# A change to a kernel

A Trainium2 kernel in raw Bass. Each change is traced through the code before it is run; then its result is given, and at the end why.

## The inputs

From the reference program:

~~~python
kernel_name = 'mk_cond_resid_d2_seqx_r4_6b2098'
_drawn_inputs = setup_inputs
def setup_inputs(seed: int=0):
    np.random.seed(seed)
    _w = jnp.asarray
    def _rec_inputs():
        import jax
        import jax.numpy as jnp
        _rk = jax.random.key(seed)
        x = -0.0003929 + 0.9999 * jax.random.normal(jax.random.fold_in(_rk, 1), (128, 64, 256), jnp.float32)
        _lenS = 64 - jax.random.randint(jax.random.fold_in(_rk, 7), (128,), 0, max(1, 64 // 4) + 1, jnp.int32)
        _lenS2 = 64 - jax.random.randint(jax.random.fold_in(_rk, 8), (128,), 0, max(1, 64 // 4) + 1, jnp.int32)
        itok_B_0_2 = jax.random.randint(jax.random.fold_in(_rk, 11), (128,), 0, 3, jnp.int32)
        condB_zX = jax.random.uniform(jax.random.fold_in(_rk, 12), (128,), jnp.float32, 0.0, 0.983423)
        condB_zY = jax.random.uniform(jax.random.fold_in(_rk, 13), (128,), jnp.float32, 0.0, 0.979075)
        condB_zR = jax.random.uniform(jax.random.fold_in(_rk, 14), (128,), jnp.float32, 0.0, 0.9968)
        return (x, itok_B_0_2, condB_zX, condB_zY, condB_zR)
    x, itok_B_0_2, condB_zX, condB_zY, condB_zR = _rec_inputs()
    def _L0_cond_setup():
        import jax, jax.numpy as jnp
        import numpy as np
        B, S, D, F, E = (8, 512, 256, 1024, 5)
        def _dense(x, wi_, wo_):
            return jax.nn.relu(x @ wi_) @ wo_
        key = jax.random.key(seed)
        ks = jax.random.split(key, 9)
        sc = 0.02
        return {'hidden_states': jax.random.normal(ks[0], (B, S, D), jnp.float32), 'type_label': jax.random.randint(ks[1], (B,), 0, E, jnp.int32), 'wi': jax.random.normal(ks[2], (E, D, F), jnp.float32) * sc, 'wo': jax.random.normal(ks[3], (E, F, D), jnp.float32) * sc, 'swi': jax.random.normal(ks[4], (2, D, F), jnp.float32) * sc, 'swo': jax.random.normal(ks[5], (2, F, D), jnp.float32) * sc, 'g1': jax.random.normal(ks[6], (3 * D, D), jnp.float32) * sc, 'g2': jax.random.normal(ks[7], (D, 3), jnp.float32) * sc}
    _L0_cond_all = _L0_cond_setup()
    _L0_cond_in = {k: v for k, v in _L0_cond_all.items() if k in ('wi', 'wo', 'swi', 'swo', 'g1', 'g2')}
    del _L0_cond_all
    def _L1_cond_setup():
        import jax, jax.numpy as jnp
        import numpy as np
        key = jax.random.key(seed)
        k1, k2, k3, k4 = jax.random.split(key, 4)
        B, H, W = (64, 256, 256)
        return {'y': jax.random.uniform(k1, (B, H, W), dtype=jnp.float32), 'zX': jax.random.uniform(k2, (B, 1), dtype=jnp.float32), 'zY': jax.random.uniform(k3, (B, 1), dtype=jnp.float32), 'zR': jax.random.uniform(k4, (B, 1), dtype=jnp.float32), 'dx': 1, 'dy': 1}
    _L1_cond_all = _L1_cond_setup()
    _L1_cond_in = {k: v for k, v in _L1_cond_all.items() if k in ()}
    del _L1_cond_all
    return {'x': x, 'itok_B_0_2': itok_B_0_2, 'condB_zX': condB_zX, 'condB_zY': condB_zY, 'condB_zR': condB_zR, 'L0_cond_wi': _L0_cond_in['wi'], 'L0_cond_wo': _L0_cond_in['wo'], 'L0_cond_swi': _L0_cond_in['swi'], 'L0_cond_swo': _L0_cond_in['swo'], 'L0_cond_g1': _L0_cond_in['g1'], 'L0_cond_g2': _L0_cond_in['g2']}
def setup_inputs(seed=0):
    import zlib
    import numpy as np
    out = dict(_drawn_inputs(seed))
    spreads = {}
    factors = {'L0_cond_g1': 8.0, 'L0_cond_g2': 8.0}
    for name, (base, spread) in spreads.items():
        noise = np.random.default_rng([zlib.crc32(name.encode()), seed]).standard_normal(out[name].shape)
        drawn = base * np.exp(spread * noise) if base else spread * noise
        out[name] = jnp.asarray(drawn.astype(out[name].dtype))
    for name, factor in factors.items():
        out[name] = (out[name] * factor).astype(out[name].dtype)
    return out
~~~

## The kernel

This version passes the check below. Parts that the changes do not touch are left out, as marked.

~~~python
from contextlib import ExitStack
import concourse.bass as bass
from concourse import mybir
F32 = mybir.dt.float32
F32R = mybir.dt.float32r
I32 = mybir.dt.int32
ALU = mybir.AluOpType
ACT = mybir.ActivationFunctionType
AX_X = mybir.AxisListType.X
NS, S, D, F, E = 128, 64, 256, 1024, 5
NC = F // 128
NBIG, NSMALL, NTINY = 13, 5, 4
NU = NBIG + NSMALL + NTINY
NSLOT = 8 * NBIG + 4 * NSMALL + 2 * NTINY
UNIT_ORDER = "BBTBBSBTBSBBTBSBSBTBSB"
UNIT_SIZE = {"B": 8, "S": 4, "T": 2}
SLOT_BASE = {"B": 0, "S": 8 * NBIG, "T": 8 * NBIG + 4 * NSMALL}
UNITS = [(SLOT_BASE[_k] + UNIT_SIZE[_k] * UNIT_ORDER[:_i].count(_k), UNIT_SIZE[_k]) for _i, _k in enumerate(UNIT_ORDER)]
NT = NS // 8
HRING = 3
NH = 4
LAG = 2
ROWS_AT = 4
WARM = 8
LAST_ORDER = (0, 3, 1, 2)
PRE, EXP, SH = "pre", "exp", "sh"
PASSES = ([(PRE, i) for i in range(2)] + [(EXP, u) for u in range(NU)] +
          [(SH, 2 * t + b) for t in range(NT) for b in range(2)])
FIRST = 2 + NU
NP = len(PASSES)
CHUNKS = [(n, c) for n in range(NP) for c in range(NC)]
G = len(CHUNKS)
def width(n):
    kind, i = PASSES[n]
    return 128 if kind == PRE else 512 if kind == SH else S * UNITS[i][1]
def blocks(n):
    return width(n) // 128
def tile_of(n):
    kind, i = PASSES[n]
    return 0 if kind == PRE else 1 + i if kind == EXP else 1 + NU + i // 2
def block_order(n):
    return LAST_ORDER if n == NP - 1 else range(blocks(n))
ACC = {}
for _n in range(NP):
    for _j in block_order(_n):
        ACC[_n, _j] = len(ACC) + 1
def acc_before(n, j):
    return max([ACC[m, j] for m in range(n) if (m, j) in ACC], default=0)
def tile_parts(n, c):
    if n == 1 and c in (4, 5):
        return [(1, c - 4)]
    return [(2, c // 6)] if n == 2 and c in (3, 6) else []
T_ORDER = ["counts"]
# ... lines 54 to 67 left out
T_AT = {key: i + 1 for i, key in enumerate(T_ORDER)}
XT_ORDER = [key for key in T_ORDER if isinstance(key, tuple)]
XT_AT = {key: i + 1 for i, key in enumerate(XT_ORDER)}
def next_tile(n, c):
    if c != (3 if n < FIRST - 1 else 4) or n < 3 or n >= NP - 2 or (n >= FIRST and PASSES[n][1] % 2 == 0):
        return None
    return tile_of(n) + 1
XZ_AT = {}
for _n, _c in CHUNKS:
    if next_tile(_n, _c) is not None:
        XZ_AT[next_tile(_n, _c)] = len(XZ_AT) + 1
LAST_PASS = {tile_of(n): n for n in range(NP)}
FIRST_CUTS = {(0, 4): [(0, 0)], (0, 5): [(0, 2)], (0, 6): [(0, 1)], (0, 7): [(0, 3)], (1, 3): [(2, 0)], (1, 6): [(2, 2)],
# ... lines 81 to 95 left out
def low_parts_at(n, c):
    if n < 2:
        return cuts_at(n, c)
    return cuts_at(n, c - 1) if c else cuts_at(n - 1, NC - 1) if n > 2 else []
CUT_ORDER = [k for n, c in CHUNKS for k in cuts_at(n, c)]
CUT_HI = {k: i + 1 for i, k in enumerate(CUT_ORDER)}
CUT_LO = CUT_HI
def slots_of(u):
    return UNITS[u]
class Tally:
    def __init__(self, sem):
        self.sem = sem
        self.n = 0
    def up(self, k=1):
        self.n += k
        return self.sem, k
def cond_resid_program(nc, x, itok, zx, zy, zr, wi, wo, swi, swo, g1, g2, out):
    eo_d = nc.dram_tensor("eo_scratch", (NS + NSLOT, S, D), F32, kind="Internal").ap()
    ctx = ExitStack()
    with ctx:
        def sb(name, shape, dt=F32, c=ctx):
            return c.enter_context(nc.sbuf_tensor(name, shape, dt))
        def sem(name):
            return ctx.enter_context(nc.semaphore(name))
        SWH = [sb(f"swh{i}", [128, 2, F], F32R) for i in range(2)]
        SWL = [sb(f"swl{i}", [128, 2, F], F32R) for i in range(2)]
        SWO = [sb(f"swo{i}", [128, NC, 2 * D], F32R) for i in range(2)]
        HH = sb("hh", [128, NH, 512], F32R)
        HL = sb("hl", [128, NH, 512], F32R)
        XH = [sb(f"xh{i}", [128, 1024], F32R) for i in range(2)]
        XL = [sb(f"xl{i}", [128, 1024], F32R) for i in range(2)]
        XF = sb("xf", [128, 2, 128])
        XS = [sb(f"xs{i}", [128, 4, D]) for i in range(2)]
        EO = [sb(f"eo{i}", [128, 4, D]) for i in range(2)]
        XZ = sb("xz", [128, 1024])
        HF = XZ[:, 0:512].rearrange("p (g n) -> p g n", g=NH)
# ... lines 132 to 134 left out
        ones = sb("ones", [128, 128])
        rowi = sb("rowi", [128, NSLOT])
        b8 = sb("b8", [128, 128])
        outdef = sb("outdef", [1, NSLOT])
        pid = sb("pid", [128, 3], I32)
        pidf = sb("pidf", [128, 3])
# ... lines 141 to 148 left out
        picked = sb("picked", [128, 7])
        msel = sb("msel", [128, NSLOT])
        rowf = sb("rowf", [1, 2, NSLOT])
        tab = sb("tab", [1, 3, NSLOT], I32)
        gT = sb("gT", [128, 6, 128])
        g2s = sb("g2s", [128, 2, 3])
        sm = sb("sm", [128, 12])
        vals = sb("vals", [128, 6])
        WB = sb("wb", [128, 6, NT])
        NZ = sb("nz", [128, NT])
        C2 = sb("c2", [128, NT])
        with ExitStack() as early:
            EWH = [sb(f"ewh{i}", [128, 2, F], F32R, early) for i in range(2)]
            EWL = [sb(f"ewl{i}", [128, 2, F], F32R, early) for i in range(2)]
            EWO = [sb(f"ewo{i}", [128, NC, 2 * D], F32R, early) for i in range(2)]
            RW = [sb(f"rw{i}", [128, 1024], F32, early) for i in range(4)]
        EI = [sb(f"ei{i}", [128, 4, D]) for i in range(2)]
        Y = [sb(f"y{i}", [128, 6, D]) for i in range(2)]
        SS = sb("ss", [128, 4, D])
        QQ = sb("qq", [128, 4, D])
        OT = [sb(f"ot{i}", [128, 4, D]) for i in range(2)]
# ... lines 170 to 175 left out
        hbank = [ctx.enter_context(nc.psum_tensor(f"hbank{i}", [128, 512], F32)) for i in range(HRING)]
        tbank = ctx.enter_context(nc.psum_tensor("tbank", [128, 512], F32))
        acc = [ctx.enter_context(nc.psum_tensor(f"acc{i}", [128, 512], F32)) for i in range(4)]
# ... lines 179 to 181 left out
        h_used = sem("h_used")
        acc_done = sem("acc_done")
        acc_hi = sem("acc_hi")
        acc_free = sem("acc_free")
        t_prod = sem("t_prod")
        t_hi = sem("t_hi")
        t_free = sem("t_free")
        x0_prod = sem("x0_prod")
        x0_done = sem("x0_done")
        w_in = [[sem(f"w_in{i}{p}") for p in range(4)] for i in range(2)]
        u_in = [sem(f"u_in{p}") for p in range(4)]
        w_hi = sem("w_hi")
        w_lo = sem("w_lo")
        xb_in = [sem(f"xb_in{i}") for i in range(2)]
        xz_done = sem("xz_done")
        xt_hi = sem("xt_hi")
        xt_lo = sem("xt_lo")
        x_in = [sem(f"x_in{i}") for i in range(2)]
        eo_out = [sem(f"eo_out{i}") for i in range(2)]
        last_out = sem("last_out")
        dve_seq = sem("dve_seq")
        quad = sem("quad")
        gate_exp = sem("gate_exp")
        consts = sem("consts")
        lapx = sem("lapx")
        itok_in = sem("itok_in")
        z_in = sem("z_in")
        g_in = sem("g_in")
        e0_in = sem("e0_in")
        ei_in = [sem(f"ei_in{i}") for i in range(2)]
        halo_in = [sem(f"halo_in{i}") for i in range(2)]
        o_out = [sem(f"o_out{i}") for i in range(2)]
        XB = RW[0:2]
        def unit_cols(a, k, w):
            return a[:, 0:2 * w].rearrange("p (g k n) -> p g k n", g=2, k=2)[:, :, k, :]
        def unit_rows(u, b, g):
            k = slots_of(u)[1]
            if k == 2:
                return slice(64 * g + 32 * b, 64 * g + 32 * b + 32), slice(0, 1)
            return slice(32 * (b % 4), 32 * (b % 4) + 32), slice(b // 4, 4, 2) if k == 8 else slice(0, 2)
        def tile_cols(a, k):
            return a[:].rearrange("p (j k n) -> p j k n", j=4, k=2)[:, :, k, :]
        def col(a):
            return a.rearrange("(p a) -> p a", a=1)
        def weights(n):
            kind, i = PASSES[n]
            if kind == EXP:
                return EWH[i % 2], EWL[i % 2], EWO[i % 2]
            return SWH[i % 2], SWL[i % 2], SWO[i % 2]
        def weight_set(n):
            kind, i = PASSES[n]
            return 2 + i if kind == EXP else i % 2
        def raw(ws, p):
            flat = (QQ, OT[0], EO[1], EO[0])[p][:].rearrange("q j d -> q (j d)") if ws == 1 else RW[p][:]
            return flat.rearrange("q (k f) -> q k f", k=2) if p < 2 else flat.rearrange("q (c d) -> q c d", c=4)
        def cut_parts(ws, p):
            wh, wl, woc = weights(ws)
            if p < 2:
                return wh[:, :, p * 512:(p + 1) * 512], wl[:, :, p * 512:(p + 1) * 512]
            cs = slice((p - 2) * 4, (p - 1) * 4)
            return woc[:, cs, 0:D], woc[:, cs, D:2 * D]
        def cut_done(ws, p):
            return w_lo, CUT_LO[ws, p]
        def piece_src(a, b, p):
            return a[:, :, p * 512:(p + 1) * 512] if p < 2 else b[:, (p - 2) * 4:(p - 1) * 4, :]
        def h_free(g):
            n, c = CHUNKS[g]
            if c == NC - 1:
                return acc_done, ACC[n, list(block_order(n))[-1]]
            return h_used, g + 1 - n
        def inner(t):
            return Y[t % 2][:, 1:5, :]
        def out_rows(a, t):
            return a[8 * t:8 * t + 8, :, :].rearrange("b (p j) d -> (b p) (j d)", j=4)
        x_slot = [0, 0]
        X_VAL = {}
        for tile in range(1 + NU + NT):
            x_slot[tile % 2] += 16 * (slots_of(tile - 1)[1] * (1 if tile <= 2 else 4) if 1 <= tile <= NU else 1)
            X_VAL[tile] = x_slot[tile % 2]
        def stores(u):
            return [(b, g) for b in range(slots_of(u)[1]) for g in ((0, 1) if slots_of(u)[1] == 2 else (None,))]
        def store_ends(u, b, g, v):
            ps, js = unit_rows(u, b, g or 0)
            to = eo_d[bass.ds(v, 1), :, :].rearrange("a (r g) d -> (a r) g d", g=2)
            return to if g is None else to[:, g:g + 1, :], EO[u % 2][ps, js, :]
        st_slot = [0, 0]
        ST_VAL = {}
        for u in range(NU):
            st_slot[u % 2] += 16 * len(stores(u)) // (2 if u == NU - 1 else 1)
            ST_VAL[u] = st_slot[u % 2]
        AT = {}
        block = ctx.enter_context(nc.Block())
        @block.vector
        def _(e):
            V = Tally(dve_seq)
            def T(i):
                return tmp[:, i:i + 1]
            e.memset(cols[:, 1:2], 1.0).then_inc(*V.up())
# ... lines 280 to 298 left out
            AT["oneh"] = V.n
            e.wait_ge(t_prod, T_AT["counts"])
            e.tensor_copy(ci[:, 4, :], tbank[:, 0:E]).then_inc(*V.up())
            e.wait_ge(dve_seq, V.n)
            e.tensor_scalar(ci[:, 5, :], tbank[:, E:2 * E], 1.0, None, ALU.add).then_inc(t_free, 1)
            e.wait_ge(x0_prod, 1)
            e.tensor_copy(XF[:].rearrange("p k n -> p (k n)"), acc[1][:, 0:256]).then_inc(x0_done, 1)
            e.wait_ge(t_free, T_AT["counts"])
            for a in range(3):
                e.tensor_scalar(ci[:, a, :], ci[:, 5, :], 3 - a, None, ALU.logical_shift_right).then_inc(*V.up())
# ... lines 309 to 316 left out
            def first_units():
# ... lines 318 to 328 left out
                e.tensor_scalar(T(4), T(3), 4.0, None, ALU.mult).then_inc(*V.up())
                e.tensor_scalar(alone, alone, -1.0, float(NSLOT // 2 - 1), ALU.mult, ALU.add).then_inc(*V.up())
                e.wait_ge(dve_seq, V.n)
                e.tensor_scalar(base, tbl[:, 12, :], T(4), None, ALU.add).then_inc(*V.up())
# ... lines 333 to 340 left out
            def own_pair():
                e.wait_ge(dve_seq, V.n)
                e.scalar_tensor_tensor(T(5), my_base, pair, my_alone, ALU.add, ALU.subtract).then_inc(*V.up())
                e.scalar_tensor_tensor(T(6), pair, my_big, my_shift, ALU.is_lt, ALU.mult).then_inc(*V.up())
                e.scalar_tensor_tensor(T(7), pair, -2.0, rank, ALU.mult, ALU.add).then_inc(*V.up())
                e.wait_ge(dve_seq, V.n)
                e.scalar_tensor_tensor(T(8), pair, my_small, T(5), ALU.is_lt, ALU.mult).then_inc(*V.up())
                e.wait_ge(dve_seq, V.n)
                e.scalar_tensor_tensor(T(9), T(8), T(6), my_alone, ALU.add, ALU.add).then_inc(*V.up())
            def own_slot():
                e.wait_ge(dve_seq, V.n)
                e.scalar_tensor_tensor(T(10), T(9), 2.0, T(7), ALU.mult, ALU.add).then_inc(*V.up())
                e.wait_ge(dve_seq, V.n)
                e.tensor_scalar(msel[:], rowi[:], T(10), None, ALU.is_equal).then_inc(*V.up())
                AT["msel"] = V.n
            def slot_table():
                e.wait_ge(t_prod, T_AT["rows"])
                e.tensor_copy(rowf[:].rearrange("p a n -> p (a n)"), tbank[0:1, 0:2 * NSLOT]).then_inc(*V.up())
                e.tensor_copy(tab[:, 2, :], tbank[0:1, 2 * NSLOT:3 * NSLOT]).then_inc(t_free, 1)
                e.wait_ge(dve_seq, V.n)
                e.tensor_copy(tab[:, 0, :], rowf[:, 0, :]).then_inc(*V.up())
                AT["samples"] = V.n
                e.wait_ge(consts, 7)
                e.scalar_tensor_tensor(rowf[:, 1, :], rowf[:, 1, :], 0.5, outdef[:],
                                       ALU.is_lt, ALU.mult).then_inc(*V.up())
                e.wait_ge(dve_seq, V.n)
                e.tensor_tensor(tab[:, 1, :], rowf[:, 0, :], rowf[:, 1, :], ALU.add).then_inc(*V.up())
                AT["targets"] = V.n
            def tile_low(tile, k):
                e.wait_ge(t_hi, XT_AT[tile, k])
                e.tensor_tensor(unit_cols(XL[tile % 2], k, 512), tbank[:].rearrange("p (g n) -> p g n", g=2),
                                unit_cols(XH[tile % 2], k, 512).bitcast(F32), ALU.subtract).then_inc(t_free, 1)
            def turn_tile(tile):
                if XZ_AT[tile] > 1:
                    e.wait_ge(xt_lo, XZ_AT[tile] - 1)
                if tile <= NU:
                    w = S * UNITS[tile - 1][1]
                    e.wait_ge(x_in[tile % 2], X_VAL[tile])
                    e.transpose(XZ[:, 0:2 * w], XS[tile % 2][:].rearrange("p j d -> p (j d)")[:, 0:2 * w]) \
                        .then_inc(xz_done, 1)
                    return
                t = tile - 1 - NU
                e.wait_ge(xb_in[t % 2], 256 * (t // 2 + 1))
                e.transpose(XZ[:], XB[t % 2][:]).then_inc(xz_done, 1)
            def tile_low_whole(tile):
                w = width(LAST_PASS[tile])
                e.wait_ge(xt_hi, XZ_AT[tile])
                e.tensor_tensor(XL[tile % 2][:, 0:2 * w], XZ[:, 0:2 * w], XH[tile % 2][:, 0:2 * w].bitcast(F32),
                                ALU.subtract).then_inc(xt_lo, 1)
            def gate_masks():
                e.tensor_scalar(mask16[:], rowi[:, 0:NT], pidf[:, 2:3], None, ALU.is_equal).then_inc(*V.up())
                e.tensor_scalar(selb[:], b8[:], pidf[:, 1:2], None, ALU.is_equal).then_inc(*V.up())
                e.wait_ge(z_in, 48)
                e.wait_ge(dve_seq, V.n)
                for a in range(3, 6):
                    e.tensor_scalar(wx[:, a, :], mask16[:], vals[:, a:a + 1], None, ALU.mult).then_inc(*V.up())
            def gate_softmax():
                e.wait_ge(t_prod, T_AT["logits"])
                e.tensor_copy(sm[:, 0:3], tbank[:, 0:3]).then_inc(t_free, 1)
                e.wait_ge(t_free, T_AT["logits"])
                e.tensor_reduce(sm[:, 3:4], sm[:, 0:3], AX_X, ALU.max).then_inc(*V.up())
                e.wait_ge(dve_seq, V.n)
# ... lines 403 to 414 left out
            def gate_spread():
                e.wait_ge(t_prod, T_AT["spread"])
                e.tensor_copy(WB[:].rearrange("p a t -> p (a t)"), tbank[:, 0:6 * NT]).then_inc(t_free, 1)
                e.wait_ge(t_free, T_AT["spread"])
                e.tensor_scalar(NZ[:], WB[:, 5, :], -1.0, None, ALU.mult).then_inc(*V.up())
                e.tensor_tensor(C2[:], WB[:, 3, :], WB[:, 4, :], ALU.add).then_inc(*V.up())
                e.wait_ge(dve_seq, V.n)
                e.tensor_scalar(C2[:], C2[:], -2.0, 1.0, ALU.mult, ALU.add).then_inc(*V.up())
                e.wait_ge(dve_seq, V.n)
                e.tensor_tensor(C2[:], C2[:], WB[:, 5, :], ALU.add).then_inc(*V.up())
                AT["wb"] = V.n
# ... lines 426 to 438 left out
            def evacuate(n):
                kind, i = PASSES[n]
                if kind == PRE:
                    e.wait_ge(acc_done, ACC[n, 0])
                    e.tensor_copy(S01[:, i, :], acc[0][:, 0:D]).then_inc(acc_free, 1)
                    return
                for j in block_order(n):
                    e.wait_ge(acc_hi, ACC[n, j] - 2)
                    if kind == EXP:
                        dst = EO[i % 2][:, j, :]
                        e.tensor_tensor(dst, acc[j][:, D:2 * D], dst, ALU.add).then_inc(acc_free, 1)
                    else:
                        t, b = i // 2, i % 2
                        dst = EO[b][:, j, :]
                        e.scalar_tensor_tensor(dst, acc[j][:, D:2 * D], WB[:, 1 + b, t:t + 1], dst,
                                               ALU.mult, ALU.add).then_inc(acc_free, 1)
                    if n == NP - 1:
                        y = inner(NT - 1)[:, j, :]
                        e.wait_ge(acc_free, ACC[n, j])
                        e.wait_ge(dve_seq, V.n)
                        e.tensor_tensor(y, y, EO[1][:, j, :], ALU.add).then_inc(*V.up())
                        AT["last", j] = V.n
            def cut_low(ws, p):
                hi, lo = cut_parts(ws, p)
                if (ws, p) == (3, 0):
                    e.wait_ge(*cut_done(1, 1))
                e.wait_ge(w_hi, CUT_HI[ws, p])
                e.tensor_tensor(lo, raw(ws, p), hi.bitcast(F32), ALU.subtract).then_inc(w_lo, 1)
            def residual(t):
                tile = 1 + NU + t
                e.wait_ge(ei_in[t % 2], 16 * (t // 2 + 1))
                e.wait_ge(x_in[tile % 2], X_VAL[tile])
                e.wait_ge(dve_seq, V.n)
                e.scalar_tensor_tensor(inner(t), EI[t % 2][:], WB[:, 0, t:t + 1], XS[tile % 2][:],
                                       ALU.mult, ALU.add).then_inc(*V.up())
                AT["residual", t] = V.n
            def add_shared(t, b):
                n = FIRST + 2 * t + b
                e.wait_ge(acc_free, ACC[n, 3])
                e.wait_ge(dve_seq, V.n)
                e.tensor_tensor(inner(t), inner(t), EO[b][:], ALU.add).then_inc(*V.up())
                AT["shared", t, b] = V.n
            def lap_x(t):
                y = inner(t)
                e.wait_ge(dve_seq, V.n)
                e.tensor_tensor(SS[:, :, 1:D - 1], y[:, :, 0:D - 2], y[:, :, 2:D], ALU.add).then_inc(*V.up())
                e.tensor_scalar(SS[:, :, 0:D:D - 1], y[:, :, 1:D:D - 3], 2.0, None, ALU.mult).then_inc(*V.up())
            def react(t):
                e.wait_ge(quad, t + 1)
                e.wait_ge(dve_seq, V.n)
                e.tensor_tensor(QQ[:], QQ[:], inner(t), ALU.mult).then_inc(*V.up())
            def add_x(t):
                e.wait_ge(dve_seq, V.n)
                e.scalar_tensor_tensor(QQ[:], SS[:], WB[:, 3, t:t + 1], QQ[:], ALU.mult,
                                       ALU.add).then_inc(*V.up())
            def lap_y(t):
                y = Y[t % 2]
                e.wait_ge(halo_in[t % 2], 96 * (t // 2 + 1))
                e.wait_ge(dve_seq, V.n)
                e.tensor_tensor(SS[:], y[:, 0:4, :], y[:, 2:6, :], ALU.add).then_inc(*V.up())
            def result(t):
                if t >= 2:
                    e.wait_ge(o_out[t % 2], 16 * (t // 2))
                e.wait_ge(dve_seq, V.n)
                e.scalar_tensor_tensor(OT[t % 2][:], SS[:], WB[:, 4, t:t + 1], QQ[:], ALU.mult,
                                       ALU.add).then_inc(*V.up())
                AT["result", t] = V.n
# ... lines 506 to 522 left out
            for g in range(G + LAG):
# ... lines 524 to 533 left out
                if (n, c) == (2, 2):
                    e.wait_ge(t_prod, T_AT["gate s"])
                    e.tensor_copy(gT[:, 2:6, :].rearrange("p a n -> p (a n)"), tbank[:]).then_inc(t_free, 1)
                if (n, c) == (FIRST, 3):
                    gate_masks()
                if (n, c) == (FIRST, 6):
                    e.wait_ge(t_prod, T_AT["gate e"])
                    e.tensor_copy(gT[:, 0:2, :].rearrange("p a n -> p (a n)"), tbank[:, 0:256]).then_inc(t_free, 1)
                if (n, c) == (FIRST, 7):
                    e.wait_ge(t_prod, T_AT["hidden"])
                    e.tensor_scalar(z1[:].rearrange("p a n -> p (a n)"), tbank[:, 0:256], 0.0, None,
                                    ALU.max).then_inc(t_free, 1)
# ... lines 546 to 583 left out
        def _(e):
# ... lines 585 to 589 left out
            e.matmul(tbank[:, 0:E], ltri[:], oneh[:], start=True, stop=True)
            e.matmul(tbank[:, E:2 * E], ones[:], oneh[:], start=True, stop=True).then_inc(t_prod, 1)
            e.wait_ge(consts, 5)
            e.wait_ge(x_in[0], X_VAL[0])
            e.transpose(acc[1][:, 0:128], XS[0][:, 0, 0:128], ident[:])
            e.transpose(acc[1][:, 128:256], XS[0][:, 0, 128:256], ident[:]).then_inc(x0_prod, 1)
            def slot_rows():
                e.wait_ge(t_free, T_AT["rows"] - 1)
                e.wait_ge(dve_seq, AT["msel"])
                for a in range(2):
                    e.matmul(tbank[0:1, a * NSLOT:(a + 1) * NSLOT], cols[:, a:a + 1], msel[:], start=True, stop=True)
                e.matmul(tbank[0:1, 2 * NSLOT:3 * NSLOT], cols[:, 2:3], msel[:], start=True,
                         stop=True).then_inc(t_prod, 1)
            def transposes(tile, k):
                src = XS[tile % 2]
                e.wait_ge(t_free, T_AT[tile, k] - 1)
                e.wait_ge(x_in[tile % 2], X_VAL[tile])
                for j in range(3):
                    e.transpose(tbank[:, j * 128:(j + 1) * 128], src[:, j, k * 128:(k + 1) * 128], ident[:])
                e.transpose(tbank[:, 384:512], src[:, 3, k * 128:(k + 1) * 128], ident[:]).then_inc(t_prod, 1)
            def gate_hidden():
                e.wait_ge(t_free, T_AT["hidden"] - 1)
                e.wait_ge(g_in, 32)
                for m in range(2):
                    for k in range(6):
                        i = e.matmul(tbank[:, m * 128:(m + 1) * 128], g1s[:, k, m * 128:(m + 1) * 128], gT[:, k, :],
                                     start=(k == 0), stop=(k == 5))
                i.then_inc(t_prod, 1)
            def first_product(g):
                n, c = CHUNKS[g]
# ... lines 620 to 634 left out
                if PASSES[n][0] == EXP:
                    xh, xl = ([unit_cols(a[tile % 2], k, w) for k in range(2)] for a in (XH, XL))
                    to = bank[:, 0:w].rearrange("p (g n) -> p g n", g=2)
                    if c == 0 and tile <= 2:
                        e.wait_ge(t_free, T_AT[tile, 1])
                    elif c == 0:
                        e.wait_ge(xt_lo, XZ_AT[tile])
                else:
                    xh, xl = ([tile_cols(a[tile % 2], k) for k in range(2)] for a in (XH, XL))
                    to = bank[:].rearrange("p (j n) -> p j n", j=4)
                    if c == 0:
                        e.wait_ge(xt_lo, XZ_AT[tile])
                if c % 4 == 0:
                    e.wait_ge(*cut_done(weight_set(n), c // 4))
# ... lines 649 to 654 left out
            def second_product(g):
# ... lines 656 to 658 left out
                if PASSES[n][0] == PRE:
                    if c == 0 and n > 0:
                        e.wait_ge(acc_free, acc_before(n, 0))
                    if c % 4 == 0:
                        e.wait_ge(w_in[n][2 + c // 4], 16)
# ... lines 664 to 670 left out
                for j in order:
                    js = slice(j * 128, (j + 1) * 128)
                    if c == 0 and acc_before(n, j):
                        e.wait_ge(acc_free, acc_before(n, j))
                    e.matmul(acc[j][:, 0:2 * D], HH[:, g % NH, js], woc[:, c, :], start=(c == 0), stop=False)
                    m = e.matmul(acc[j][:, D:2 * D], HL[:, g % NH, js], woc[:, c, 0:D], start=False, stop=last)
# ... lines 677 to 680 left out
            for g in range(G + LAG):
# ... lines 682 to 687 left out
                if (n, c) == (2, 2):
                    e.wait_ge(t_free, T_AT["gate s"] - 1)
                    e.wait_ge(acc_free, ACC[1, 0])
                    for a in range(2):
                        for k in range(2):
                            i = e.transpose(tbank[:, (2 * a + k) * 128:(2 * a + k + 1) * 128],
                                            S01[:, a, k * 128:(k + 1) * 128], ident[:])
                    i.then_inc(t_prod, 1)
                if (n, c) == (FIRST, 6):
                    e.wait_ge(t_free, T_AT["gate e"] - 1)
                    e.wait_ge(e0_in, 16)
                    e.transpose(tbank[:, 0:128], E0[:, 0:128], ident[:])
                    e.transpose(tbank[:, 128:256], E0[:, 128:256], ident[:]).then_inc(t_prod, 1)
                if (n, c) == (FIRST, 7):
                    gate_hidden()
                if (n, c) == (FIRST + 1, 0):
                    e.wait_ge(t_free, T_AT["logits"] - 1)
                    e.matmul(tbank[:, 0:3], z1[:, 0, :], g2s[:, 0, :], start=True, stop=False)
                    e.matmul(tbank[:, 0:3], z1[:, 1, :], g2s[:, 1, :], start=False, stop=True).then_inc(t_prod, 1)
                if (n, c) == (FIRST + 1, 1):
                    e.wait_ge(t_free, T_AT["spread"] - 1)
                    e.wait_ge(dve_seq, AT["gates"])
                    e.matmul(tbank[:, 0:6 * NT], selb[:], wx[:].rearrange("p a t -> p (a t)"), start=True,
                             stop=True).then_inc(t_prod, 1)
                if g < G:
                    first_product(g)
# ... lines 714 to 716 left out
        def _(e):
            regs = [e.alloc_register(f"first{k}") for k in range(4)]
            e.dma_start(itk[:], col(itok)).then_inc(itok_in, 16)
            def tile_high(tile, k):
                e.wait_ge(t_prod, T_AT[tile, k])
                e.activation(unit_cols(XH[tile % 2], k, 512), tbank[:].rearrange("p (g n) -> p g n", g=2),
                             ACT.Copy).then_inc(t_hi, 1)
            def tile_high_whole(tile):
                w = width(LAST_PASS[tile])
                e.wait_ge(xz_done, XZ_AT[tile])
                e.wait_ge(h_prod, (LAST_PASS[tile - 2] + 1) * NC)
                e.activation(XH[tile % 2][:, 0:2 * w], XZ[:, 0:2 * w], ACT.Copy).then_inc(xt_hi, 1)
            def hidden_high(g):
                n, c = CHUNKS[g]
                w = width(n)
                e.wait_ge(h_prod, g + 1)
                if g >= 2 * NC + NH:
                    e.wait_ge(*h_free(g - NH))
                e.activation(HH[:, g % NH, 0:w], hbank[g % HRING][:, 0:w], ACT.Relu).then_inc(h_hi, 1)
            def evacuate(n):
                kind, i = PASSES[n]
                for j in block_order(n):
                    if kind == EXP:
                        if j == 0 and i < 2:
                            e.wait_ge(*cut_done(1, 3 - i))
                        if j == 0 and i >= 2:
                            e.wait_ge(eo_out[i % 2], ST_VAL[i - 2])
                        e.wait_ge(acc_done, ACC[n, j])
                        e.activation(EO[i % 2][:, j, :], acc[j][:, 0:D], ACT.Copy).then_inc(acc_hi, 1)
                        continue
                    t, b = i // 2, i % 2
                    if j == 0 and t == 0:
                        e.wait_ge(eo_out[b], ST_VAL[NU - 1 if (NU - 1) % 2 == b else NU - 2])
                        e.wait_ge(last_out, 8 * slots_of(NU - 1)[1])
                        e.wait_ge(t_free, T_AT["spread"])
                    if j == 0 and t >= 1:
                        e.wait_ge(dve_seq, AT["shared", t - 1, b])
                    e.wait_ge(acc_done, ACC[n, j])
                    e.activation(EO[b][:, j, :], acc[j][:, 0:D], ACT.Copy,
                                 scale=WB[:, 1 + b, t:t + 1]).then_inc(acc_hi, 1)
            def cut_high(ws, p):
                if ws < 2:
                    e.wait_ge(w_in[ws][p], 16)
                else:
                    e.wait_ge(u_in[p], 16 * (ws - 1))
                    if ws >= 4:
                        e.wait_ge(acc_done, ACC[ws - 2, blocks(ws - 2) - 1])
                e.activation(cut_parts(ws, p)[0], raw(ws, p), ACT.Copy).then_inc(w_hi, 1)
            def first_samples():
                e.wait_ge(t_free, T_AT["rows"])
                e.wait_ge(dve_seq, AT["samples"])
                for b in range(1, 8, 2):
                    e.reg_load(regs[b // 2], tab[0:1, 0, b:b + 1])
                    v = e.snap(regs[b // 2], min_val=0, max_val=NS - 1)
                    ps, js = unit_rows(0, b, 0)
                    e.dma_start(XS[1][ps, js, :], x[bass.ds(v, 1), :, :].rearrange("a (r g) d -> (a r) g d", g=2)) \
                        .then_inc(x_in[1], 16)
            def quadratic(t):
                e.wait_ge(dve_seq, AT["shared", t, 1])
                if t == 0:
                    e.wait_ge(dve_seq, AT["wb"])
                if t >= 1:
                    e.wait_ge(dve_seq, AT["result", t - 1])
                e.activation(QQ[:], inner(t), ACT.Identity, scale=NZ[:, t:t + 1], bias=C2[:, t:t + 1]).then_inc(quad, 1)
# ... lines 781 to 808 left out
        def _(e):
            reg = e.alloc_register("expert")
            e.iota(pid[:, 0:1], [[1, 1]], base=0, channel_multiplier=1).then_inc(consts, 1)
            e.memset(ones[:], 1.0).then_inc(consts, 1)
            e.iota(rowi[:], [[1, NSLOT]], base=0, channel_multiplier=0,
                   allow_small_or_imprecise_dtypes=True).then_inc(consts, 1)
            e.wait_ge(consts, 3)
# ... lines 816 to 819 left out
            e.iota(b8[:], [[1, 8], [0, 16]], base=0, channel_multiplier=0,
                   allow_small_or_imprecise_dtypes=True).then_inc(consts, 1)
            e.iota(outdef[:], [[1, NSLOT]], base=NS, channel_multiplier=0,
                   allow_small_or_imprecise_dtypes=True).then_inc(consts, 1)
            def load_unit(u, pieces):
                ws = 2 + u
                e.reg_load(reg, tab[0:1, 2, slots_of(u)[0]:slots_of(u)[0] + 1])
                v = e.snap(reg, min_val=0, max_val=E - 1)
                a = wi[bass.ds(v, 1), :, :].rearrange("a (k p) f -> p (a k) f", p=128)
                b = wo[bass.ds(v, 1), :, :].rearrange("a (c p) d -> p (a c) d", p=128)
                for p in pieces:
                    e.wait_ge(*cut_done(0 if ws == 2 else ws - 1, p))
                    if ws == 2:
                        if p:
                            e.wait_ge(x_in[1], X_VAL[1])
                        g = 3 if p in (0, 2) else 7
                        if p < 2:
                            e.wait_ge(h_prod, g + 1)
                        else:
                            e.wait_ge(*h_free(g))
                    e.dma_start(raw(ws, p), piece_src(a, b, p)).then_inc(u_in[p], 16)
            e.wait_ge(t_free, T_AT["rows"])
            e.wait_ge(dve_seq, AT["samples"])
            load_unit(0, (0, 2, 1))
            load_unit(0, (3,))
            targets = [e.alloc_register(f"target{k}") for k in range(4)]
            def store_unit(u, part=1):
                s0, k = slots_of(u)
                e.wait_ge(acc_free, ACC[2 + u, blocks(2 + u) - 1])
                for i, (b, g) in enumerate(stores(u)[::part]):
                    e.reg_load(targets[i % 4], tab[0:1, 1, s0 + b:s0 + b + 1])
                    v = e.snap(targets[i % 4], min_val=0, max_val=NS + NSLOT - 1)
                    to, of = store_ends(u, b, g, v)
                    e.dma_start(to, of).then_inc(eo_out[u % 2], 16)
            e.wait_ge(dve_seq, AT["targets"])
            for u in range(1, NU):
                load_unit(u, (0, 2))
                if u >= 3:
                    store_unit(u - 3)
                load_unit(u, (1, 3))
            store_unit(NU - 3)
            store_unit(NU - 2)
            store_unit(NU - 1, 2)
            t = NT - 1
            for j in LAST_ORDER:
                y = inner(t)[:, j, :]
                e.wait_ge(dve_seq, AT["last", j])
                e.wait_ge(dve_seq, AT["result", t - 1])
                e.tensor_tensor(SS[:, j, 1:D - 1], y[:, 0:D - 2], y[:, 2:D], ALU.add).then_inc(lapx, 1)
                e.tensor_tensor(SS[:, j, 0:D:D - 1], y[:, 1:D:D - 3], y[:, 1:D:D - 3], ALU.add).then_inc(lapx, 1)
        @block.sync
        def _(e):
            regs = [e.alloc_register(f"sample{k}") for k in range(4)]
            def table_value(row, slot, k, hi):
                e.reg_load(regs[k], tab[0:1, row, slot:slot + 1])
                return e.snap(regs[k], min_val=0, max_val=hi)
            def load_unit_x(u, part=None):
                tile = 1 + u
                s0, k = slots_of(u)
                if tile == 2:
                    e.wait_ge(x0_prod, 1)
                    e.wait_ge(x_in[1], X_VAL[1])
                if tile in (3, 4):
                    e.wait_ge(t_prod, T_AT[tile - 2, 1])
                if tile >= 5:
                    e.wait_ge(xz_done, XZ_AT[tile - 2])
                to = XS[tile % 2][:].rearrange("p j d -> p (j d)")[:, 0:128 * k].rearrange("p (c b n) -> p c b n", c=4, b=k)
                for b in part or range(k):
                    v = table_value(0, s0 + b, b % 4, NS - 1)
                    sample = x[bass.ds(v, 1), :, :]
                    if tile <= 2:
                        ps, js = unit_rows(u, b, 0)
                        e.dma_start(XS[tile % 2][ps, js, :], sample.rearrange("a (r g) d -> (a r) g d", g=2)) \
                            .then_inc(x_in[tile % 2], 16)
                        continue
                    rows = sample.rearrange("a (r g) (k d) -> (a r) (g k) d", g=2, k=2)
                    for q in range(4):
                        qs = slice(32 * q, 32 * q + 32)
                        e.dma_start(to[qs, :, b, :], rows[:, :, qs]).then_inc(x_in[tile % 2], 16)
            def store_last():
                u = NU - 1
                s0, k = slots_of(u)
                e.wait_ge(acc_free, ACC[2 + u, blocks(2 + u) - 1])
                for i, (b, g) in enumerate(stores(u)[1::2]):
                    v = table_value(1, s0 + b, i % 4, NS + NSLOT - 1)
                    to, of = store_ends(u, b, g, v)
                    e.dma_start(to, of).then_inc(last_out, 16)
            def load_tile_x(t):
                tile = 1 + NU + t
                if t < 2:
                    e.wait_ge(xz_done, XZ_AT[tile - 2])
                else:
                    e.wait_ge(dve_seq, AT["residual", t - 2])
                e.dma_start(XS[tile % 2][:].rearrange("p j d -> p (j d)"), out_rows(x, t)).then_inc(x_in[tile % 2], 16)
            def load_tile_blocks(t):
                if t == 0:
                    e.wait_ge(*cut_done(1 + NU, 0))
                if t == 1:
                    e.wait_ge(*cut_done(1 + NU, 1))
                if t >= 2:
                    e.wait_ge(xz_done, XZ_AT[NU + t - 1])
                to = XB[t % 2][:].rearrange("p (j n) -> p j n", n=128)
                for q in range(4):
                    rows = x[8 * t + 2 * q:8 * t + 2 * q + 2, :, :].rearrange("b (m j) (k d) -> (b m) (j k) d", j=4, k=2)
                    for a in range(4):
                        e.dma_start(to[32 * a:32 * a + 32, :, 32 * q:32 * q + 32],
                                    rows[:, :, 32 * a:32 * a + 32]).then_inc(xb_in[t % 2], 16)
            def load_tile_eo(t):
                if t >= 2:
                    e.wait_ge(dve_seq, AT["residual", t - 2])
                e.dma_start(EI[t % 2][:].rearrange("p j d -> p (j d)"), out_rows(eo_d, t)).then_inc(ei_in[t % 2], 16)
            def shifted(t):
                y = Y[t % 2]
                for a, b in ((0, 112), (112, 127)):
                    e.dma_start(y[a + 1:b + 1, 0, :], y[a:b, 4, :]).then_inc(halo_in[t % 2], 16)
                    e.dma_start(y[a:b, 5, :], y[a + 1:b + 1, 1, :]).then_inc(halo_in[t % 2], 16)
            def halos(t):
                e.wait_ge(dve_seq, AT["shared", t, 1])
                shifted(t)
            def reflected(t):
                y = Y[t % 2]
                e.wait_ge(halo_in[t % 2], 96 * (t // 2) + 64)
                e.dma_start(y[0:128:16, 0, :], y[0:128:16, 2, :]).then_inc(halo_in[t % 2], 16)
                e.dma_start(y[15:128:16, 5, :], y[15:128:16, 3, :]).then_inc(halo_in[t % 2], 16)
            e.dma_start(XS[0][:, 0, :], x[:, 0, :]).then_inc(x_in[0], 16)
            for i in range(2):
                for p in (0, 2, 1, 3):
                    src = piece_src(swi[i].rearrange("(k p) f -> p k f", p=128),
                                    swo[i].rearrange("(c p) d -> p c d", p=128), p)
                    e.dma_start(raw(i, p), src).then_inc(w_in[i][p], 16)
            e.wait_ge(t_free, T_AT["rows"])
            e.wait_ge(dve_seq, AT["samples"])
            load_unit_x(0, range(0, 8, 2))
            load_unit_x(1)
            for a, z in enumerate((zx, zy, zr)):
                e.dma_start(vals[:, 3 + a:4 + a], col(z)).then_inc(z_in, 16)
            e.dma_start(g2s[:], g2.rearrange("(k p) d -> p k d", p=128)).then_inc(g_in, 16)
            e.wait_ge(dve_seq, AT["targets"])
            for u in range(NU):
                if u + 2 < NU:
                    load_unit_x(u + 2)
                elif u + 2 == NU:
                    load_tile_x(0)
                if u == NU - 1:
                    load_tile_blocks(0)
            store_last()
            e.wait_ge(eo_out[0], ST_VAL[NU - 1 if NU % 2 else NU - 2])
            e.wait_ge(eo_out[1], ST_VAL[NU - 2 if NU % 2 else NU - 1])
            e.wait_ge(last_out, 8 * slots_of(NU - 1)[1])
            e.dma_start(E0[:], eo_d[0:NS, 0, :]).then_inc(e0_in, 16)
            e.dma_start(g1s[:], g1.rearrange("(k p) d -> p k d", p=128)).then_inc(g_in, 16)
            load_tile_eo(0)
            load_tile_x(1)
            load_tile_blocks(1)
            load_tile_eo(1)
            for t in range(1, NT):
                halos(t - 1)
                reflected(t - 1)
                if t + 1 < NT:
                    load_tile_blocks(t + 1)
                    load_tile_x(t + 1)
                    load_tile_eo(t + 1)
                e.wait_ge(dve_seq, AT["result", t - 1])
                e.dma_start(out_rows(out, t - 1),
# ... lines 984 to 996 left out
_INS = ["x", "itok_B_0_2", "condB_zX", "condB_zY", "condB_zR", "L0_cond_wi", "L0_cond_wo", "L0_cond_swi",
        "L0_cond_swo", "L0_cond_g1", "L0_cond_g2"]
def kernel(**inputs):
# ... lines 1000 to 1004 left out
    for name in _INS:
        a = np.ascontiguousarray(inputs[name])
        arrays[f"in_{name}"] = a
        args.append(nc.dram_tensor(f"in_{name}", a.shape, mybir.dt.from_np(a.dtype), kind="ExternalInput").ap())
    args.append(nc.dram_tensor("out_0", (NS, S, D), F32, kind="ExternalOutput").ap())
# ... lines 1010 to 1013 left out
~~~

## The check

Each version is built for the chip and then run in the instruction-level simulator with its race detector on. The run must end, and the outputs must be finite and agree with the reference within bounds. A version can fail by a data race, a semaphore race, a deadlock, NaN or inf, wrong values, a read of memory that it has not written, or a refusal by the build. The simulator fills memory that was never written with NaN and refuses most reads of bytes that still belong to an earlier tile.

## Change 1, to the kernel above

~~~diff
--- before.py
+++ after.py
@@ -892,10 +892,8 @@
                         e.dma_start(XS[tile % 2][ps, js, :], sample.rearrange("a (r g) d -> (a r) g d", g=2)) \
                             .then_inc(x_in[tile % 2], 16)
                         continue
-                    rows = sample.rearrange("a (r g) (k d) -> (a r) (g k) d", g=2, k=2)
-                    for q in range(4):
-                        qs = slice(32 * q, 32 * q + 32)
-                        e.dma_start(to[qs, :, b, :], rows[:, :, qs]).then_inc(x_in[tile % 2], 16)
+                    rows = sample.rearrange("a (r g) (k q n) -> q (a r g k) n", g=2, k=2, q=4)
+                    e.dma_start(to[:, :, b, :], rows).then_inc(x_in[tile % 2], 16)
             def store_last():
                 u = NU - 1
                 s0, k = slots_of(u)
~~~

### Trace

1. The diff has one hunk, in `load_unit_x` on the sync queue, on the branch for `tile >= 3`.
 - The source view changes from `"(a r) (g k) d"`, sliced four times by `qs`, to `"q (a r g k) n"` with q=4.
 - Four `dma_start` calls per sample, each with `.then_inc(x_in[tile % 2], 16)`, become one call with one such increment.
 - The destination changes from `to[qs, :, b, :]` to `to[:, :, b, :]`, in XS[tile % 2].
 - Touched: XS[0], XS[1], x_in[0], x_in[1]. No PSUM bank is involved.

2. Source order. A sample is 64×256. The strides are r 512, g 256, k 128, q 32, n 1. The group (a r g k) has counts 1, 32, 2, 2, and its strides nest exactly: 128·2=256, 256·2=512. It is therefore one dimension of step 128 and count 128, and `rows` is [4, 128, 32].
 The destination `to[:, :, b, :]` is [128, 4, 32], with c stepping 32·k elements.
 In flattened order, source element (q, 4r+2g+k, n) has position q·4096 + (4r+2g+k)·32 + n. Destination element (p, c, n) has position p·128 + c·32 + n. They match at p=32q+r, c=2g+k. The old code sent the same element to the same place. Read in element order, the values are the same.

3. Does the builder accept two sides of equal size but unequal shape? Both hold 16384 elements, but the shapes are [4,128,32] and [128,4,32]. The printed passing calls pair equal shapes, so they do not settle it. The Trainium skill's DMA page describes taking the slowest dimension of each side and dividing both, which allows unequal dimensions on the chip. It does not state the builder's check. A refusal here remains possible and unproven.

4. Partition rule. The SBUF side steps partitions only in dim 0 (128 partitions), then c, then n within the row. That form is legal. The innermost run is 32 fp32 = 128 bytes, contiguous. 512 runs per sample are far below the 65,535 descriptor limit per engine.

5. Semaphore totals on the producer side. The waits use `X_VAL[tile]`, built by `16 * (slots_of(tile - 1)[1] * (1 if tile <= 2 else 4) ...)`, and the diff leaves that line alone.
 - Slot 1: tile 1 (unit 0, B, k=8) adds 128, so X_VAL[1]=128. Tile 3 (unit 2, T, k=2) adds 16·2·4=128, so X_VAL[3]=256.
 - Slot 0: tile 0 gives 16. Tile 2 (unit 1, B) adds 128, giving 144. Tile 4 (unit 3, B) adds 512, giving 656.

6. What arrives now? Unit 0 sends four even samples from sync and four odd ones from `first_samples`, so x_in[1]=128. Unit 2 then issues two DMAs, so x_in[1]=128+32=160, against a wait for 256. On slot 0, unit 3 issues eight, 144+128=272, against 656. A single DMA still contributes 16 in full, whatever its number of engines, so the spray does not make up the missing 96.

7. Could a later load on slot 1 fill the gap? The next load there is tile 5 (unit 4). It first runs `e.wait_ge(xz_done, XZ_AT[tile - 2])`, that is XZ_AT[3]. `next_tile(3, 3)` returns tile_of(3)+1 = 3, the first entry, so XZ_AT[3]=1. The only printed increments of xz_done come from `turn_tile`, and for tile 3 that follows `e.wait_ge(x_in[tile % 2], X_VAL[tile])`, value 256. Sync waits for the transpose and the vector queue waits for the load. The loop closes.

8. The rest of the program. PE needs xt_lo for tile 3 before its products (`elif c == 0: e.wait_ge(xt_lo, XZ_AT[tile])`). The scalar engine needs xz_done in `tile_high_whole`. Both come after the stuck transpose. The call site of `turn_tile` is among left-out lines, but sync's own wait for xz_done ≥ 1 is printed, and it cannot be met without that transpose.

9. Races. The reuse waits ahead of the loads are kept: `t_prod` for tiles 3 and 4, `xz_done` from tile 5. Each sample b has its own columns inside `to`, so the merged DMAs of one unit write disjoint bytes. The wait counts are too high rather than too low, so no reader starts early, and no unwritten byte is read before the stall.

10. Weighing. The increments fall to a quarter while X_VAL keeps its factor of 4. The stall at tile 3 (160 of 256) is met on every schedule. The only thing that could come ahead of it is a builder refusal over the differing shapes, which the printed lines do not show. The forecast is a hang: vector at x_in[1] ≥ 256, sync at xz_done ≥ 1.

Verdict before the run: it deadlocks (chance of passing: 2 in 100).

### Result

The version deadlocked.

~~~text
DeadlockException: Deadlock detected!
simulate(): machine quiescent with 45 timeline(s) still parked — deadlock:
  core 0 I-13629: parked on SemWait { wait: SyncWait { sync_type: semaphore, id: 128, ant_name: Some("xz_done"), wait_mode: sem_ge_imm, wait_value: Some(1), wait_reg: None }, receive_overhead_ns: 0 }
  core 0 I-15061: parked on SemWait { wait: SyncWait { sync_type: semaphore, id: 125, ant_name: Some("w_lo"), wait_mode: sem_ge_imm, wait_value: Some(17), wait_reg: None }, receive_overhead_ns: 8 }
  core 0 I-255: parked on SemWait { wait: SyncWait { sync_type: semaphore, id: 132, ant_name: Some("x_in1"), wait_mode: sem_ge_imm, wait_value: Some(256), wait_reg: None }, receive_overhead_ns: 7 }
  core 0 I-2597: parked on SemWait { wait: SyncWait { sync_type: semaphore, id: 102, ant_name: Some("h_lo"), wait_mode: sem_ge_imm, wait_value: Some(28), wait_reg: None }, receive_overhead_ns: 29 }
[cut]
~~~

## Trying a fix

Steps 5 to 7 found this. The message's `x_in1` wait for 256 is `X_VAL[3]`, and only 160 arrive; its `xz_done` wait for 1 is `XZ_AT[3]`, behind that transpose. `X_VAL` must count one increment of 16 per sample at every unit tile.

~~~diff
--- before.py
+++ after.py
@@ -257,5 +257,5 @@
         X_VAL = {}
         for tile in range(1 + NU + NT):
-            x_slot[tile % 2] += 16 * (slots_of(tile - 1)[1] * (1 if tile <= 2 else 4) if 1 <= tile <= NU else 1)
+            x_slot[tile % 2] += 16 * (slots_of(tile - 1)[1] if 1 <= tile <= NU else 1)
             X_VAL[tile] = x_slot[tile % 2]
         def stores(u):
~~~

`X_VAL[3]` becomes 128+32=160 and `X_VAL[4]` 144+128=272, exactly what the merged DMAs supply; later tiles follow the same table. The build reached the simulator, so the unequal shapes were accepted. The flattened orders match, and the reuse waits still order each slot's next load after its reader. The remaining risk is that the simulator pairs the [4, 128, 32] and [128, 4, 32] sides differently, which would give wrong values. Chance of passing: 90 in 100.

The patched version passed the check.

The pass confirms that the merged DMAs meet the patched totals, and that both sides, of shapes [4, 128, 32] and [128, 4, 32], pair into the right values; the patched version was not run on a chip. The patch cures the fault, adds no order and gives up nothing of the merge.

## Why change 1 failed

The rule is arithmetic in the code: a wait must be reachable by the increments issued. Before the change, four DMAs per sample matched the factor 4 in `X_VAL`.

A chip would hang too (not run), since the code has each DMA add 16 and the Trainium skill's DMA page says the semaphore reaches that full increment whatever number of engines takes part.

The trace in hindsight. The forecast of a hang was right. Steps 6 and 7 decided it, and both hold. Step 3's doubt about unequal shapes is settled: the failing version built and ran as far as the stall, and the patched version keeps the same pair of shapes and passes. Step 8 noted that the call of `turn_tile` is left out; the message shows a queue parked at that tile's wait, `x_in1` for 256, so the call was reached. Step 2's claim of equal values was not tested by the first run, which stalled first; the pass of the patched version bears it out.

To carry over. When DMAs that share a completion semaphore are merged or split, recompute every wait value derived from their number, and follow the first unreachable wait to see whether a later load could still fill the gap.
